# A change to a kernel

A Trainium2 kernel in raw Bass. Each change is traced through the code before it is run; then its result is given, and at the end why.

## The inputs

From the reference program:

~~~python
kernel_name = 'mk_cond_seq_d4_seqx_r8_0c1cfa'
~~~

The reference program's inputs, by name, type and shape:

~~~text
x: float32 [2, 512, 128]
cond_1024: float32 [2, 128]
fside_1x1xSxS_0: float32 [1, 1, 512, 512]
L0_cond_norm_g: float32 [128]
L0_cond_norm_b: float32 [128]
L0_cond_Wq: float32 [128, 128]
L0_cond_bq: float32 [128]
L0_cond_Wk: float32 [128, 128]
L0_cond_bk: float32 [128]
L0_cond_Wv: float32 [128, 128]
L0_cond_bv: float32 [128]
L0_cond_emb_W: float32 [128, 256]
L0_cond_emb_b: float32 [256]
L0_cond_sn_g: float32 [128]
L0_cond_sn_b: float32 [128]
L0_cond_out_W: float32 [128, 128]
L0_cond_out_b: float32 [128]
L1_cond_ada_w: float32 [128, 768]
L1_cond_ada_b: float32 [768]
L1_cond_ssm_w1: float32 [128, 128]
L1_cond_ssm_b1: float32 [128]
L1_cond_ssm_w2: float32 [128, 128]
L1_cond_ssm_b2: float32 [128]
L1_cond_ff_w1: float32 [128, 256]
L1_cond_ff_b1: float32 [256]
L1_cond_ff_w2: float32 [256, 128]
L1_cond_ff_b2: float32 [128]
L2_cond_norm1_g: float32 [128]
L2_cond_norm1_b: float32 [128]
L2_cond_Wq: float32 [128, 128]
L2_cond_Wk: float32 [128, 128]
L2_cond_Wv: float32 [128, 128]
L2_cond_Wo: float32 [128, 128]
L2_cond_norm2_g: float32 [128]
L2_cond_norm2_b: float32 [128]
L2_cond_W1: float32 [128, 512]
L2_cond_W2: float32 [512, 128]
L2_cond_ada_W: float32 [128, 768]
L2_cond_ada_b: float32 [768]
L3_cond_qkv_w: float32 [384, 128]
L3_cond_q_bias: float32 [128]
L3_cond_v_bias: float32 [128]
L3_cond_scale_mul: float32 [1, 16, 1, 1]
L3_cond_proj_w: float32 [128, 128]
L3_cond_proj_b: float32 [128]
L3_cond_fc1_w: float32 [512, 128]
L3_cond_fc1_b: float32 [512]
L3_cond_fc2_w: float32 [128, 512]
L3_cond_fc2_b: float32 [128]
L3_cond_ada_w: float32 [768, 128]
L3_cond_ada_b: float32 [768]
~~~

## The kernel

This version passes the check below. Parts that the changes do not touch are left out, as marked.

~~~python
from contextlib import ExitStack
import numpy as np
import concourse.bass as bass
from concourse import mybir
ALU = mybir.AluOpType
ACT = mybir.ActivationFunctionType
AX = mybir.AxisListType
F32 = mybir.dt.float32
F32R = mybir.dt.float32r
P = 128
B, T, H, DH = 2, 512, 16, 8
# ... lines 12 to 22 stand in the diff
LN_STATE = [0, None, 1, 2, 3, 4, 5, 6]
NMOD = 20
# ... lines 25 to 35 stand in the diff
_at = 0
for _name, _n in [("modb", NMOD), ("g", 2 * NLN), ("b", 2 * NLN), ("outb", 2 * NUP), ("eps", NLN), ("bk", 1),
# ... lines 38 to 44 stand in the diff
    (5, 4, "l2_a", "l2_b", None, ACT.Gelu, 4),
    (7, 4, "l3_a", "l3_b", "l3_a", ACT.Gelu_apprx_tanh, 6),
]
def build(nc, xT, loads, bias_q, bias_k, const_rows, out):
    ctx = ExitStack()
    with ctx:
        def sb(name, shape, dt=F32):
            return ctx.enter_context(nc.sbuf_tensor(name, shape, dt))
        def sem(name):
            return ctx.enter_context(nc.semaphore(name))
        wt, load_of = {}, {}
# ... lines 56 to 64 left out
        vec = wt["vec"]
        ones, ident, blocks, sumsel = wt["ones"], wt["ident"], wt["blocks"], wt["sumsel"]
# ... lines 67 to 81 left out
        gate = sb("gate", [P, NUP, B])
        gate_b = sb("gate_b", [P, NUP, B])
        qs = sb("qs", [P, B, T])
        qd = hid[:, 0]
        qe = hid[:, 1]
# ... lines 87 to 99 stand in the diff
        ql = [hid[:, 2 + t].bitcast(F32R) for t in range(2)]
        vx = sb("vx", [P, NG, TT, HG, SP])
# ... lines 102 to 121 stand in the diff
        ld_w = [sem(f"ld_w{n}") for n in range(len(W_LOADS))]
        ld_bq, ld_bk = sem("ld_bias_q"), sem("ld_bias_k")
        s_silc, s_modmm, s_mod, s_modok = sem("silu_cond"), sem("mod_products"), sem("mod_steps"), sem("mods_ready")
        s_x, s_xb = sem("x_ready"), sem("x_plus_bias")
# ... lines 126 to 128 left out
        s_q0, s_k0, s_v0 = sem("l0_q"), sem("l0_k"), sem("l0_v")
        s_qstep, s_qd, s_qe, s_qp = sem("l0_q_steps"), sem("l0_q_shifted"), sem("l0_q_exp"), sem("l0_q_probs")
        s_kstep, s_kb, s_ke = sem("l0_k_steps"), sem("l0_k_shift"), sem("l0_k_exp")
        s_vtok, s_ktT, s_ktok, s_ctx, s_ctxm, s_qTp, s_qT, s_y, s_ysb, s_silh, s_o0 = (
            sem(n) for n in ("l0_v_ready", "l0_k_turned", "l0_k_tokens", "l0_ctx", "l0_ctx_ready", "l0_q_turned",
                             "l0_q_features", "l0_y", "l0_y_ready", "l0_silu", "l0_out"))
# ... lines 135 to 148 stand in the diff
            if k == 0:
                eng.wait_ge(ld_x[b], 16)
            else:
                eng.wait_ge(s_x, 2 * (k - 1) + b + 1)
        def loaded(eng, name):
# ... lines 154 to 159 stand in the diff
            at += 2 * m[1]
        up_of_mlp = {m[6]: n for n, m in enumerate(MLPS)}
        block = ctx.enter_context(nc.Block())
        @block.sync
        def _(sp):
            sp.dma_start(state[0][:, 0, :], xT[:, 0, :]).then_inc(ld_x[0], 16)
            sp.dma_start(tiles[0][:], loads[0]).then_inc(ld_w[0], 16)
# ... lines 167 to 174 stand in the diff
                for t, value in enumerate("qk"):
                    sp.dma_start(scratch[a, value][:, :, SPLIT:SHIFT, :].rearrange("i j r n -> (i j) r n"),
                                 const_rows[t]).then_inc(s_rows, 16)
            for a in range(2):
                s = att[a]
                for b in range(B):
                    for t in range(2):
                        sp.wait_ge(s["lo"], 2 * b + t + 1)
                        rows = [(qh, 0), (qh, 1), (ql, 2)] if t == 0 else [(qh, 0), (ql, 1), (qh, 2)]
                        for half, r in rows:
# ... lines 185 to 216 stand in the diff
            sp.wait_ge(s_out, 16 * B)
        @block.tensor
        def _(pe):
            mm = nc.tensor.matmul
            def norm(n):
                for b in range(B):
                    if LN_STATE[n] is None:
                        pe.wait_ge(s_ysb, b + 1)
                        src = ysb
                    else:
                        x_ready(pe, LN_STATE[n], b)
                        src = state[LN_STATE[n] % 2]
                    mm(ps[:, b, :], ones, src[:, b, :], start=True, stop=True).then_inc(s_mean, 1)
                for b in range(B):
                    pe.wait_ge(s_sq, nth(n, b))
                    mm(ps[:, 2 + b, :], ones, sq[:, b, :], start=True, stop=True).then_inc(s_var, 1)
            def mlp(m):
                n, nb, w1, w2, _, _, _ = MLPS[m]
                base = mlp_base[m]
                for b in range(B):
# ... lines 237 to 242 stand in the diff
                for b in range(B):
                    for j in range(nb):
                        pe.wait_ge(s_hid, base + b * nb + j + 1)
                        last = mm(ps[:, b, :], w(w2, j * P), hid[:, j, b, :], start=(j == 0), stop=(j == nb - 1))
# ... lines 247 to 300 stand in the diff
                        if b == 0:
                            loaded(pe, "l2_q")
                        for n, name in enumerate(("l2_q", "l2_qr", "l2_k", "l2_kr")):
# ... lines 304 to 306 left out
                        for t in range(TT):
                            last = mm(ps[:, b, t * P:(t + 1) * P], xm[:, b, t * P:(t + 1) * P], w("l2_v"),
                                      start=True, stop=True)
                        last.then_inc(s["v_mm"], 1)
                else:
                    for b in range(B):
# ... lines 313 to 315 left out
                        for t in range(TT):
                            last = mm(ps[:, b, t * P:(t + 1) * P], xm[:, b, t * P:(t + 1) * P], w("l3_v"),
                                      start=True, stop=True)
                        last.then_inc(s["v_mm"], 1)
# ... lines 320 to 350 stand in the diff
            for j in range(NMOD):
                if j == 2:
                    loaded(pe, "mod")
                wj = w("mod0", j * P) if j < 2 else w("mod", (j - 2) * P)
                last = mm(ps[:, 7, 2 * j:2 * j + 2], wj, silc[:], start=True, stop=True)
            last.then_inc(s_modmm, 1)
            for b in range(B):
                pe.wait_ge(s_ln, nth(0, b))
                for t in range(TT):
                    last = mm(ps[:, 4 + b, t * P:(t + 1) * P], xm[:, b, t * P:(t + 1) * P], w("l0_q"), start=True, stop=True)
                last.then_inc(s_q0, 1)
                for t in range(TT):
                    last = mm(ps[:, b, t * P:(t + 1) * P], xm[:, b, t * P:(t + 1) * P], w("l0_v"), start=True, stop=True)
# ... lines 364 to 371 left out
            for b in range(B):
                pe.wait_ge(s_ktok, b + 1)
                pe.wait_ge(s_vtok, b + 1)
                for t in range(TT):
                    last = mm(ps[:, b, 0:P], ktok[:, b, t * P:(t + 1) * P], vtok[:, b, t * P:(t + 1) * P],
                              start=(t == 0), stop=(t == TT - 1))
                last.then_inc(s_ctx, 1)
            for b in range(B):
                pe.wait_ge(s_qp, b + 1)
                for t in range(TT):
                    last = nc.tensor.transpose(ps[:, 4 + b, t * P:(t + 1) * P], qp[:, b, t * P:(t + 1) * P], ident)
                last.then_inc(s_qTp, 1)
            for b in range(B):
                pe.wait_ge(s_qT, b + 1)
                pe.wait_ge(s_ctxm, b + 1)
                mm(ps[:, 2 + b, :], ctxm[:, b, :], qT[:, b, :], start=True, stop=True).then_inc(s_y, 1)
            norm(1)
            for b in range(B):
                pe.wait_ge(s_silh, b + 1)
# ... lines 391 to 396 stand in the diff
            attention(0)
            norm(5)
            mlp(2)
            norm(6)
            loaded(pe, "l3_q")
            attention(1)
            norm(7)
            mlp(3)
# ... lines 405 to 411 stand in the diff
                    if LN_STATE[n] is None:
                        dv.wait_ge(s_ysb, b + 1)
# ... lines 414 to 419 stand in the diff
                    V.tensor_tensor(xn[:, b, :], xc[:, b, :], rstd[:, b, :], ALU.mult).then_inc(s_xnn, 1)
                    dv.wait_ge(s_xnn, nth(n, b))
                    V.tensor_scalar(xm[:, b, :], xn[:, b, :], ln_a[:, n, b:b + 1], ln_b[:, n, b:b + 1],
                                    ALU.mult, ALU.add).then_inc(s_ln, 1)
# ... lines 424 to 437 left out
                V.tensor_tensor(ql[t][:, b, :], src, qh[t][:, b, :].bitcast(F32), ALU.subtract).then_inc(s["lo"], 1)
            def attention(a):
# ... lines 440 to 444 left out
                            V.tensor_tensor(dst[:, b, :], ps[:, 4 + n, :], wt[name], ALU.mult).then_inc(s["rot"], 1)
# ... lines 446 to 450 left out
                            V.tensor_tensor(dst, x1[:, b, :], x2[:, b, :], ALU.add).then_inc(s["qf"], 1)
# ... lines 452 to 459 left out
                else:
# ... lines 461 to 472 left out
                        V.tensor_scalar((lnv, rstd)[t][:, b, :], ps[:, 4 + n, :], 1e-24, None, ALU.max).then_inc(s["t2"], 1)
                    for n in range(4):
                        b, t = n // 2, n % 2
                        dv.wait_ge(s["nrm"], n + 1)
                        src = (xn, qs)[t][:, b, :]
                        dv.wait_ge(s["rot"], n + 1)
# ... lines 479 to 497 stand in the diff
                            if i >= 2:
                                dv.wait_ge(s["m_turned"], i - 1)
                            m = mx[i % 2][:].rearrange("p (q j) -> p q j", q=TT)
                            V.tensor_scalar(nmx[i % 2][:, :, 0, :], m, -1.0, None, ALU.mult).then_inc(s["nm_hi"], 1)
                            dv.wait_ge(s["nm_hi"], i + 1)
# ... lines 503 to 512 stand in the diff
            V.tensor_copy(gate[:, 0, :], wt["cond"]).then_inc(s_modok, 1)
            V.tensor_copy(identr[:], ident).then_inc(s_idr, 1)
            dv.wait_ge(s_modok, 2)
            norm(0)
# ... lines 517 to 552 left out
            for b in range(B):
                dv.wait_ge(s_v0, b + 1)
                dv.wait_ge(s_var, nth(0, b))
                V.tensor_tensor(vtok[:, b, :].rearrange("p (t n) -> p t n", t=TT),
                                ps[:, b, :].rearrange("p (t n) -> p t n", t=TT),
                                wt["l0_bv"].unsqueeze(1).to_broadcast([P, TT, P]), ALU.add).then_inc(s_vtok, 1)
            for b in range(B):
# ... lines 560 to 569 stand in the diff
                dv.wait_ge(s_kstep, b + 5)
                dv.wait_ge(s_ctx, b + 1)
                V.scalar_tensor_tensor(out=ctxm[:, b, :], in0=ps[:, b, 0:P], scalar=kmx[:, b, 0:1], in1=blocks,
                                       op0=ALU.mult, op1=ALU.mult).then_inc(s_ctxm, 1)
            for b in range(B):
                dv.wait_ge(s_qTp, b + 1)
                V.tensor_copy(qT[:, b, :], ps[:, 4 + b, :]).then_inc(s_qT, 1)
# ... lines 577 to 593 stand in the diff
            update(4, s_m2, 4)
            norm(6)
            attention(1)
            update(5, att[1]["proj"], 0)
# ... lines 598 to 600 left out
        def _(act):
            A = nc.scalar.activation
            def log_exp_table():
                nc.scalar.preload_act_table_set("natural_log_exp_and_others")
            def norm(n):
                log_exp_table()
                for b in range(B):
                    act.wait_ge(s_xc, nth(n, b))
                    A(sq[:, b, :], xc[:, b, :], ACT.Square).then_inc(s_sq, 1)
                for b in range(B):
                    act.wait_ge(s_var, nth(n, b))
                    A(lnv[:, b, :], ps[:, 2 + b, :], ACT.Ln, bias=v1("eps", n)).then_inc(s_lnv, 1)
                    act.wait_ge(s_lnv, nth(n, b))
                    A(rstd[:, b, :], lnv[:, b, :], ACT.Exp, scale=-0.5).then_inc(s_rstd, 1)
# ... lines 615 to 622 left out
            def attention(a):
# ... lines 624 to 629 left out
                else:
# ... lines 631 to 646 left out
                    for n in range(4):
                        b, t = n // 2, n % 2
                        act.wait_ge(s["t1"], 5 + n)
                        A((xc, sq)[t][:, b, :], (xc, sq)[t][:, b, :], ACT.Ln).then_inc(s["t1"], 1)
                        act.wait_ge(s["t1"], 10 + n)
                        A((lnv, rstd)[t][:, b, :], (xc, sq)[t][:, b, :], ACT.Exp, scale=-1.0).then_inc(s["nrm"], 1)
                    for n in range(4):
# ... lines 654 to 691 stand in the diff
            for b in range(B):
                act.wait_ge(s_kb, b + 1)
                A(ke[:, b, :], ps[:, 2 + b, :], ACT.Exp, bias=kmx[:, b, 2:3], accum_out=kmx[:, b, 3:4]).then_inc(s_ke, 1)
# ... lines 695 to 722 left out
        def _(gp):
            G = nc.gpsimd
# ... lines 725 to 731 left out
            G.tensor_scalar(qmul[:, 0:1], v1("scale"), float(np.log(100.0)), None, ALU.min).then_inc(s_idr, 1)
            def biased(k):
                for b in range(B):
                    x_ready(gp, k, b)
                    G.tensor_scalar(state_b[:, b, :], state[k % 2][:, b, :], gate_b[:, k, b:b + 1], None,
# ... lines 737 to 756 stand in the diff
            biased(2)
            attention(0)
            biased(5)
            attention(1)
            biased(6)
def kernel(**inputs):
# ... lines 763 to 772 left out
    inv = 1.0 / 10000.0 ** (np.arange(0, DH, 2, dtype=f) / f(DH))
# ... lines 774 to 788 left out
    mod = np.stack([E[l][:, j] for l, j in order], 1)
# ... lines 790 to 792 left out
        return np.stack([c for c in cols for _ in range(B)], 1)
    vec = np.zeros((P, NVEC), f)
# ... lines 795 to 805 left out
    put("l1_c", d["L1_cond_ff_b1"].reshape(2, P).T)
    put("l3_a", d["L3_cond_fc1_b"].reshape(4, P).T)
    put("l3_bq", d["L3_cond_q_bias"])
    put("scale", np.repeat(d["L3_cond_scale_mul"].reshape(H), DH))
# ... lines 810 to 821 stand in the diff
        "l1_a": d["L1_cond_ssm_w1"], "l1_b": d["L1_cond_ssm_w2"], "l1_c": d["L1_cond_ff_w1"], "l1_d": blocked(d["L1_cond_ff_w2"]),
        "cos": cos, "sin": sin, "qcos": cos * root, "qsin": sin * root,
        "l2_q": d["L2_cond_Wq"], "l2_qr": d["L2_cond_Wq"][:, turn], "l2_k": d["L2_cond_Wk"], "l2_kr": d["L2_cond_Wk"][:, turn],
        "l2_v": d["L2_cond_Wv"], "l2_o": strips(d["L2_cond_Wo"]), "l2_a": d["L2_cond_W1"], "l2_b": blocked(d["L2_cond_W2"]),
        "l3_q": qkv[:, :P], "l3_k": qkv[:, P:2 * P], "l3_v": qkv[:, 2 * P:], "l3_bv": wide(d["L3_cond_v_bias"]),
        "l3_o": strips(d["L3_cond_proj_w"].T), "l3_a": d["L3_cond_fc1_w"].T, "l3_b": blocked(d["L3_cond_fc2_w"].T),
# ... lines 828 to 841 left out
~~~

## The check

Each version is built for the chip and then run in the instruction-level simulator with its race detector on. The run must end, and the outputs must be finite and agree with the reference within bounds. A version can fail by a data race, a semaphore race, a deadlock, NaN or inf, wrong values, a read of memory that it has not written, or a refusal by the build. The simulator fills memory that was never written with NaN and refuses most reads of bytes that still belong to an earlier tile. The race detector takes semaphore waits and drains, with what follows from them, as order. Queue order serves between TensorE's matmuls and transposes, except in the row-tile case below; on another engine it does not order a compute instruction's write after an earlier compute instruction's read, whatever the distance. It also counts as data races, when nothing orders them, two engines on one PSUM bank and 32-partition quadrant, reads included; two matmuls from different row tiles of one tiling mode into one bank and quadrant; and two Pool instructions in which different Q7 cores both read or both write the same 16 partitions, the cores being counted from each operand's start partition. A wait on an engine's compute instruction covers its earlier compute instructions. Most reads of SBUF or PSUM bytes last written under another tensor's name are refused, padding included.

## Change 1, to the kernel above

~~~diff
--- before.py
+++ after.py
@@ -12,11 +12,15 @@
 TT = T // P
 HG = 4
 NG = B * H // HG
+NE = NG * HG * TT
 GB = H // HG
 SP = 32
 SPLIT = 3 * DH
 SHIFT = SPLIT + 2
 RING = 3
+DVE_HEADS = (1, 2, 3)
+BOUND, MARGIN = 75.0, 5.0
+BANKS = 3
 LAG = 24
 LN_EPS = [1e-5, 1e-5, 1e-6, 1e-6, 1e-5, 1e-5, 1e-6, 1e-6]
 NLN = len(LN_EPS)
@@ -25,11 +29,11 @@
 NUP = 7
 NO_BIAS = (3, 4)
 W_LOADS = [
-    [("ones", 128), ("cond", 2), ("vec", 200), ("mod0", 256), ("ident", 128), ("blocks", 128), ("l0_q", 128),
+    [("ones", 128), ("cond", 2), ("scales", 16), ("vec", 100), ("mod0", 256), ("ident", 128), ("blocks", 128), ("l0_q", 128),
      ("l0_k", 128), ("l0_v", 128), ("l0_bq", 128), ("l0_bv", 128), ("l0_o", 128)],
     [("mod", 18 * 128), ("l1_a", 128), ("l1_b", 128), ("l1_c", 256), ("l1_d", 256)],
     [("cos", 512), ("sin", 512), ("qcos", 512), ("qsin", 512), ("l2_q", 128), ("l2_qr", 128), ("l2_k", 128),
-     ("l2_kr", 128), ("l2_v", 128), ("l2_o", 512), ("sumsel", 128), ("l2_a", 512), ("l2_b", 512)],
+     ("l2_kr", 128), ("l2_v", 128), ("l2_o", 512), ("sumsel", HG), ("l2_a", 512), ("l2_b", 512)],
     [("l3_q", 128), ("l3_k", 128), ("l3_v", 128), ("l3_bv", 128), ("l3_o", 512), ("l3_a", 512), ("l3_b", 512)],
 ]
 VEC = {}
@@ -38,7 +42,7 @@
                   ("l1_a", 1), ("l1_c", 2), ("l2_a", 0), ("l3_a", 4), ("l3_bq", 1), ("scale", 1)]:
     VEC[_name] = _at
     _at += _n
-NVEC = 200
+NVEC = 100
 MLPS = [
     (2, 1, "l1_a", "l1_b", "l1_a", ACT.Gelu, 1),
     (3, 2, "l1_c", "l1_d", "l1_c", ACT.Gelu_apprx_tanh, 2),
@@ -87,13 +91,11 @@
         qp = hid[:, 2]
         qmx = sb("qmx", [P, B, TT * H])
         qsum = sb("qsum", [P, B, TT * H])
-        qrec = sb("qrec", [P, B, TT * H])
         kmx = sb("kmx", [P, B, 4])
         ke = hid[:, 3]
         ktok = lnv
         vtok = sq
         qT = rstd
-        ctxm = sb("ctxm", [P, B, P])
         ysb = qs
         silh = xc
         qh = [hid[:, t].bitcast(F32R) for t in range(2)]
@@ -102,20 +104,27 @@
         qg = [sb(f"qg{u}", [P, T], F32R) for u in range(RING)]
         kg = [sb(f"kg{u}", [P, HG, T], F32R) for u in range(RING)]
         vg = [sb(f"vg{u}", [P, TT, HG, SP]) for u in range(2)]
+        diag = vg[0][:, :, :, :].rearrange("p t j n -> p (t j n)")
         mx = [sb(f"mx{u}", [P, TT * HG]) for u in range(2)]
         nmx = [sb(f"nmx{u}", [P, TT, 2, HG], F32R) for u in range(2)]
         mrow = [sb(f"mrow{u}", [HG * 2, T], F32R) for u in range(2)]
         prob = [sb(f"prob{n}", [P, 2, T]) for n in range(4)]
         osb = [sb(f"osb{u}", [P, T]) for u in range(2)]
+        inv = [sb(f"inv{u}", [P, TT * HG]) for u in range(2)]
         orec = [sb(f"orec{u}", [P, T]) for u in range(2)]
         onorm = hid[:, :, :, :].rearrange("p a b t -> p (a b) t")
         junk = [sb(f"junk{n}", [P, T]) for n in range(2)]
+        ctxm = junk[0][:, 0:B * P].rearrange("p (b n) -> p b n", b=B)
         bq_sb = wt["mod"][:, 0:TT * T].rearrange("p (q n) -> p q n", q=TT)
         bk_hi = sb("bias_k_hi", [P, TT, T], F32R)
         bk_lo = sb("bias_k_lo", [P, TT, T], F32R)
-        bk_sb = prob
+        bk_all = sb("bias_k", [P, TT, T])
+        bk_sb = [bk_all[:, t, :] for t in range(TT)]
         identr = sb("identr", [P, P], F32R)
         qmul = sb("qmul", [P, 2])
+        flag = sb("flag", [1, 1], mybir.dt.int32)
+        smax = sb("smax", [1, 1])
+        bmax = sb("bmax", [P, 2 * TT])
         scratch = {(a, t): nc.dram_tensor(f"split_{t}{a}", [NG, HG, SHIFT, T], F32).ap() for a in range(2) for t in "qk"}
         ps = ctx.enter_context(nc.psum_tensor("ps", [P, 8, T], F32))
         ld_x = [sem(f"ld_x{b}") for b in range(B)]
@@ -135,14 +144,22 @@
         s_rows = sem("rows_written")
         s_ones, s_idr, s_bks = sem("ones_rows"), sem("ident_rounded"), sem("bias_split")
         att = []
-        for a in range(2):
+        for a in range(3):
             att.append({n: sem(f"{n}{a}") for n in (
-                "qkv", "rot", "qsum", "hi", "lo", "split_w0", "split_w1", "v_mm", "v_ready", "stage0", "stage1", "stage2",
-                "mrow_in0", "mrow_in1", "a_score", "a_max", "nm_hi", "nm_lo", "m_turned", "m_row", "b_score", "b_exp", "pv", "o_copied",
-                "o_sum", "o_log", "o_rec", "o_norm", "v_group", "proj", "t1", "t2", "qf", "nrm")})
+                "stage0", "stage1", "stage2", "mrow_in0", "mrow_in1", "a_score", "a_max", "nm_hi", "nm_lo", "m_turned",
+                "m_row", "b_raw", "b_score", "b_exp", "pv", "o_copied", "o_sum", "o_inv", "o_spread", "o_rec", "o_norm", "v_group")})
+            if a < 2:
+                att[a] |= {n: sem(f"{n}{a}") for n in (
+                    "qkv", "rot", "qsum", "hi", "lo", "split_w0", "split_w1", "v_mm", "v_ready", "proj", "t1", "t2", "qf",
+                    "nrm")}
+        BOUNDED = 2
+        s_flag0, s_flag, s_bmax, s_bshift, s_bdiag, s_bspread = (
+            sem(n) for n in ("flag_max", "flag", "bias_max", "bias_shift_spread", "bias_diag", "bias_shifted"))
         s_out = sem("out_written")
         def w(name, a=0, n=P):
             return wt[name][:, a:a + n]
+        def prob_of(e):
+            return prob[e % 8 // 2][:, e % 2, :]
         def v1(name, k=0):
             return vec[:, VEC[name] + k:VEC[name] + k + 1]
         def x_ready(eng, k, b):
@@ -154,6 +171,13 @@
             eng.wait_ge(ld_w[load_of[name]], 16)
         def nth(n, b):
             return 2 * n + b + 1
+        def by_bound(eng, program):
+            eng.wait_ge(s_flag, 1)
+            unbounded = eng.value_load(flag[0:1, 0:1], min_val=0, max_val=1)
+            with eng.If(unbounded == 0):
+                program(BOUNDED)
+            with eng.Else():
+                program(1)
         mlp_base, at = [], 0
         for m in MLPS:
             mlp_base.append(at)
@@ -167,8 +191,7 @@
             sp.dma_start(state[0][:, 1, :], xT[:, 1, :]).then_inc(ld_x[1], 16)
             for n in range(1, len(W_LOADS)):
                 sp.dma_start(tiles[n][:], loads[n]).then_inc(ld_w[n], 16)
-            for t in range(TT):
-                sp.dma_start(bk_sb[t][:, 0, :], bias_k[:, t, :]).then_inc(ld_bk, 16)
+            sp.dma_start(bk_all[:], bias_k).then_inc(ld_bk, 16)
             sp.wait_ge(s_modmm, 1)
             sp.dma_start(bq_sb, bias_q).then_inc(ld_bq, 16)
             for a in range(2):
@@ -185,32 +208,38 @@
                             dst = scratch[a, "qk"[t]][b * GB:(b + 1) * GB, :, r * DH:(r + 1) * DH, :]
                             sp.dma_start(dst.rearrange("g j d n -> (g j) d n"),
                                          half[t][:, b, :].bitcast(F32)).then_inc(s[f"split_w{b}"], 16)
-                def stage(i):
-                    if i >= RING:
-                        sp.wait_ge(s["b_score"], 8 * (i - RING + 1))
-                    for j in range(HG):
-                        rows = slice(SP * j, SP * j + SHIFT)
-                        sp.dma_start(qg[i % RING][rows, :].bitcast(F32), scratch[a, "q"][i, j]).then_inc(s[f"stage{i % RING}"], 16)
-                        sp.dma_start(kg[i % RING][rows, j, :].bitcast(F32), scratch[a, "k"][i, j]).then_inc(s[f"stage{i % RING}"], 16)
-                def stage_m(i):
-                    sp.wait_ge(s["m_row"], i + 1)
-                    for t in range(2):
-                        sp.dma_start(qg[i % RING][SPLIT + t::SP, :].bitcast(F32),
-                                     mrow[i % 2][t * HG:(t + 1) * HG, :].bitcast(F32)).then_inc(s[f"mrow_in{i % 2}"], 16)
+                def groups(v):
+                    s = att[v]
+                    def stage(i):
+                        if i >= RING:
+                            sp.wait_ge(s["b_raw"], 16 * (i - RING + 1))
+                        for j in range(HG):
+                            rows = slice(SP * j, SP * j + SHIFT)
+                            done = s[f"stage{i % RING}"]
+                            sp.dma_start(qg[i % RING][rows, :].bitcast(F32), scratch[a, "q"][i, j]).then_inc(done, 16)
+                            sp.dma_start(kg[i % RING][rows, j, :].bitcast(F32), scratch[a, "k"][i, j]).then_inc(done, 16)
+                    def stage_m(i):
+                        sp.wait_ge(s["m_row"], i + 1)
+                        for t in range(2):
+                            sp.dma_start(qg[i % RING][SPLIT + t::SP, :].bitcast(F32),
+                                         mrow[i % 2][t * HG:(t + 1) * HG, :].bitcast(F32)).then_inc(s[f"mrow_in{i % 2}"], 16)
+                    stage(0)
+                    stage(1)
+                    if v != BOUNDED:
+                        stage_m(0)
+                    for i in range(NG):
+                        if i + 2 < NG:
+                            stage(i + 2)
+                        if v != BOUNDED and i + 1 < NG:
+                            stage_m(i + 1)
                 sp.wait_ge(s["split_w0"], 16 * 6)
+                sp.wait_ge(s["split_w1"], 16 * 6)
                 sp.wait_ge(s_rows, 64)
                 if a == 0:
                     sp.wait_ge(s_ones, 6)
-                stage(0)
-                stage(1)
-                stage_m(0)
-                for i in range(NG):
-                    if i == 0:
-                        sp.wait_ge(s["split_w1"], 16 * 6)
-                    if i + 2 < NG:
-                        stage(i + 2)
-                    if i + 1 < NG:
-                        stage_m(i + 1)
+                    groups(0)
+                else:
+                    by_bound(sp, groups)
             for b in range(B):
                 x_ready(sp, NUP, b)
                 sp.dma_start(out[:, b, :], state[NUP % 2][:, b, :]).then_inc(s_out, 16)
@@ -237,6 +266,8 @@
                     pe.wait_ge(s_ln, nth(n, b))
                     for j in range(nb):
                         c = b * nb + j
+                        if m == 1 and c == 3:
+                            pe.wait_ge(s_bks, TT)
                         if c >= 4:
                             pe.wait_ge(s_hid, base + c - 3)
                         mm(ps[:, 4 + c % 4, :], w(w1, j * P), xm[:, b, :], start=True, stop=True).then_inc(s_m1, 1)
@@ -247,54 +278,106 @@
                     last.then_inc(s_m2, 1)
             def attention(a):
                 s = att[a]
-                def a_pair(k):
-                    for n in range(2 * k, 2 * k + 2):
+                def softmax(v):
+                    s = att[v]
+                    ring = 2 * BANKS if v == BOUNDED else BANKS
+                    def a_block(n):
                         i, qt, j = n // 16, n % 16 // 4, n % 4
                         if n % 16 == 0:
                             pe.wait_ge(s[f"stage{i % RING}"], 2 * HG * 16 * (i // RING + 1))
-                        if n >= 2:
-                            pe.wait_ge(s["a_max"], n - 1)
-                        mm(ps[:, 4 + n % 2, :], qg[i % RING][:, qt * P:(qt + 1) * P], kg[i % RING][:, j, :],
+                        if n >= BANKS:
+                            pe.wait_ge(s["a_max"], n - BANKS + 1)
+                        mm(ps[:, BANKS + n % BANKS, :], qg[i % RING][:, qt * P:(qt + 1) * P], kg[i % RING][:, j, :],
                            start=True, stop=True).then_inc(s["a_score"], 1)
-                def turn_max(i):
-                    pe.wait_ge(s["nm_lo"], i + 1)
-                    if i >= 3:
-                        pe.wait_ge(s["o_log"], i - 2)
-                    for qt in range(TT):
-                        last = nc.tensor.transpose(ps[0:2 * HG, 7, qt * P:(qt + 1) * P],
-                                                   nmx[i % 2][:, qt, :, :].rearrange("p t j -> p (t j)").bitcast(F32),
-                                                   ident)
-                    last.then_inc(s["m_turned"], 1)
-                def scores(c):
-                    i, kt, p = c // 8, c % 8 // 2, c % 2
-                    if c % 8 == 0:
-                        pe.wait_ge(s[f"mrow_in{i % 2}"], 32 * (i // 2 + 1))
-                    if c >= 2:
-                        pe.wait_ge(s["b_exp"], c - 1)
-                    for j in (2 * p, 2 * p + 1):
-                        last = mm(ps[:, 2 * (c % 2) + j % 2, :], kg[i % RING][:, j, kt * P:(kt + 1) * P], qg[i % RING][:],
-                                  start=True, stop=(a == 0))
-                    if a == 1:
-                        for j in range(2):
+                    def turn_max(i):
+                        pe.wait_ge(s["nm_lo"], i + 1)
+                        if i >= 1:
+                            pe.wait_ge(s["m_row"], i)
+                        if i >= 2:
+                            pe.wait_ge(s["o_inv"], i - 1)
+                        for qt in range(TT):
+                            last = nc.tensor.transpose(ps[0:2 * HG, 7, qt * P:(qt + 1) * P],
+                                                       nmx[i % 2][:, qt, :, :].rearrange("p t j -> p (t j)").bitcast(F32),
+                                                       ident)
+                        last.then_inc(s["m_turned"], 1)
+                    def score(e):
+                        i, kt, j = e // 16, e % 16 // 4, e % 4
+                        if e % 16 == 0:
+                            if v == BOUNDED:
+                                pe.wait_ge(s[f"stage{i % RING}"], 2 * HG * 16 * (i // RING + 1))
+                            else:
+                                pe.wait_ge(s[f"mrow_in{i % 2}"], 32 * (i // 2 + 1))
+                        if e >= ring:
+                            pe.wait_ge(s["b_exp"], e - ring + 1)
+                        biased = v == 1 or v == BOUNDED and j not in DVE_HEADS
+                        last = mm(ps[:, e % ring, :], kg[i % RING][:, j, kt * P:(kt + 1) * P], qg[i % RING][:],
+                                  start=True, stop=not biased)
+                        if biased:
                             for half in (bk_hi, bk_lo):
-                                last = mm(ps[:, 2 * (c % 2) + j, :], identr[:], half[:, kt, :], start=False,
-                                          stop=(half is bk_lo))
-                    last.then_inc(s["b_score"], 1)
-                def values(n):
-                    i, kt = n // TT, n % TT
-                    pe.wait_ge(s["b_exp"], 2 * n + 2)
-                    if kt == 0:
-                        pe.wait_ge(s["v_group"], i + 1)
+                                last = mm(ps[:, e % ring, :], identr[:], half[:, kt, :], start=False, stop=(half is bk_lo))
+                        last.then_inc(s["b_raw"], 1)
+                    def values(n):
+                        i, kt = n // TT, n % TT
+                        pe.wait_ge(s["b_exp"], 4 * n + 4)
+                        if kt == 0:
+                            pe.wait_ge(s["v_group"], i + 1)
+                            if i >= 1:
+                                pe.wait_ge(s["o_copied"], i)
+                        for j in range(HG):
+                            last = mm(ps[SP * j:SP * (j + 1), 6, :], vg[i % 2][:, kt, j, :], prob_of(4 * n + j),
+                                      start=(kt == 0), stop=(kt == TT - 1))
+                        last.then_inc(s["pv"], 1)
+                    def turn_sums(i):
+                        pe.wait_ge(s["o_copied"], i + 1)
                         if i >= 1:
-                            pe.wait_ge(s["o_copied"], i)
-                    for j in range(HG):
-                        last = mm(ps[SP * j:SP * (j + 1), 6, :], vg[i % 2][:, kt, j, :],
-                                  prob[(2 * n + j // 2) % 4][:, j % 2, :], start=(kt == 0), stop=(kt == TT - 1))
-                    last.then_inc(s["pv"], 1)
-                def sums(i):
-                    pe.wait_ge(s["o_copied"], i + 1)
-                    pe.wait_ge(s["m_row"], min(i + 3, NG))
-                    mm(ps[:, 7, :], sumsel, osb[i % 2][:], start=True, stop=True).then_inc(s["o_sum"], 1)
+                            pe.wait_ge(s["o_rec"], i)
+                        if v != BOUNDED:
+                            pe.wait_ge(s["m_row"], min(i + 2, NG))
+                        for qt in range(TT):
+                            last = mm(ps[:, 7, qt * HG:(qt + 1) * HG], osb[i % 2][:, qt * P:(qt + 1) * P], sumsel,
+                                      start=True, stop=True)
+                        last.then_inc(s["o_sum"], 1)
+                    def spread(i):
+                        pe.wait_ge(s["o_inv"], i + 1)
+                        if v != BOUNDED:
+                            pe.wait_ge(s["m_row"], min(i + 3, NG))
+                        for qt in range(TT):
+                            for j in range(HG):
+                                wide = inv[i % 2][:, qt * HG + j:qt * HG + j + 1].to_broadcast([P, SP])
+                                last = mm(ps[SP * j:SP * (j + 1), 7, qt * P:(qt + 1) * P], wide, ident, start=True, stop=True)
+                        last.then_inc(s["o_spread"], 1)
+                    if v != BOUNDED:
+                        for n in range(LAG):
+                            if n == 20:
+                                turn_max(0)
+                            a_block(n)
+                    back = ring + 3
+                    for e in range(NE + back - 2):
+                        i = e // 16
+                        if e < NE:
+                            score(e)
+                        if v != BOUNDED and e + LAG < NE:
+                            a_block(e + LAG)
+                        if e >= back and (e - back) % 4 == 0:
+                            values((e - back) // 4)
+                        if v != BOUNDED and e % 16 == 11 and i + 1 < NG:
+                            turn_max(i + 1)
+                        if e % 16 == (15 if v == BOUNDED else 6) and 1 <= i < NG:
+                            turn_sums(i - 1)
+                        if v != BOUNDED and e % 16 == 14 and 1 <= i < NG:
+                            spread(i - 1)
+                        if v == BOUNDED and e % 16 == 3 and 2 <= i < NG:
+                            spread(i - 2)
+                    if v == BOUNDED:
+                        spread(NG - 2)
+                    turn_sums(NG - 1)
+                    spread(NG - 1)
+                    for b in range(B):
+                        for g in range(GB):
+                            pe.wait_ge(s["o_norm"], b * GB + g + 1)
+                            last = mm(ps[:, b, :], w(("l2_o", "l3_o")[a], g * P), onorm[:, b * GB + g, :],
+                                      start=(g == 0), stop=(g == GB - 1))
+                        last.then_inc(att[a]["proj"], 1)
                 if a == 0:
                     for b in range(B):
                         pe.wait_ge(s_ln, nth(4, b))
@@ -320,31 +403,10 @@
                     for n in range(4):
                         pe.wait_ge(s["t1"], n + 1)
                         mm(ps[:, 4 + n, :], blocks, (xc, sq)[n % 2][:, n // 2, :], start=True, stop=True).then_inc(s["qsum"], 1)
-                for k in range(LAG // 2):
-                    if k == 10:
-                        turn_max(0)
-                    a_pair(k)
-                for c in range(8 * NG + 3):
-                    i = c // 8
-                    if c < 8 * NG:
-                        scores(c)
-                        if 2 * c + LAG < 16 * NG:
-                            a_pair(c + LAG // 2)
-                    if c % 2 == 1 and c >= 3:
-                        values((c - 3) // 2)
-                    if c % 8 == 5 and i + 1 < NG:
-                        turn_max(i + 1)
-                    if c % 8 == 3 and i >= 1 and c < 8 * NG:
-                        pass
-                    if c % 8 == 7 and i >= 1:
-                        sums(i - 1)
-                sums(NG - 1)
-                for b in range(B):
-                    for g in range(GB):
-                        pe.wait_ge(s["o_norm"], b * GB + g + 1)
-                        last = mm(ps[:, b, :], w(("l2_o", "l3_o")[a], g * P), onorm[:, b * GB + g, :],
-                                  start=(g == 0), stop=(g == GB - 1))
-                    last.then_inc(s["proj"], 1)
+                if a == 0:
+                    softmax(0)
+                else:
+                    by_bound(pe, softmax)
             loaded(pe, "ones")
             pe.wait_ge(s_silc, 1)
             norm(0)
@@ -391,6 +453,8 @@
                 mm(ps[:, b, :], w("l0_o"), silh[:, b, :], start=True, stop=True).then_inc(s_o0, 1)
             norm(2)
             mlp(0)
+            pe.wait_ge(s_bdiag, TT)
+            mm(ps[:, 7, :], ones, diag, start=True, stop=True).then_inc(s_bspread, 1)
             norm(3)
             mlp(1)
             norm(4)
@@ -405,7 +469,7 @@
         @block.vector
         def _(dv):
             V = nc.vector
-            def norm(n):
+            def norm(n, meanwhile=None):
                 for b in range(B):
                     dv.wait_ge(s_mean, nth(n, b))
                     src = ysb if LN_STATE[n] is None else state[LN_STATE[n] % 2]
@@ -414,6 +478,8 @@
                     else:
                         x_ready(dv, LN_STATE[n], b)
                     V.tensor_tensor(xc[:, b, :], src[:, b, :], ps[:, b, :], ALU.subtract).then_inc(s_xc, 1)
+                if meanwhile:
+                    meanwhile()
                 for b in range(B):
                     dv.wait_ge(s_rstd, nth(n, b))
                     dv.wait_ge(s_xc, nth(n, b))
@@ -479,19 +545,19 @@
                         V.scalar_tensor_tensor(out=src, in0=src, scalar=(qmul[:, 1:2], 1.0)[t], in1=(lnv, rstd)[t][:, b, :],
                                                op0=ALU.mult, op1=ALU.mult).then_inc(s["qf"], 1)
                         split_pair(s, b, t, src, s["qf"], n + 1)
-                def maxima(k):
-                    for n in range(2 * k, 2 * k + 2):
+                def softmax(v):
+                    s = att[v]
+                    def maximum(n):
                         i, c = n // 16, n % 16
-                        if c == 0 and i >= 2:
-                            dv.wait_ge(s["nm_lo"], i - 1)
                         dv.wait_ge(s["a_score"], n + 1)
                         dst = mx[i % 2][:, c:c + 1]
-                        if a == 0:
-                            V.tensor_reduce(dst, ps[:, 4 + n % 2, :], AX.X, ALU.max).then_inc(s["a_max"], 1)
+                        bank = ps[:, BANKS + n % BANKS, :]
+                        if v == 0:
+                            V.tensor_reduce(dst, bank, AX.X, ALU.max).then_inc(s["a_max"], 1)
                         else:
                             if n >= 2:
                                 dv.wait_ge(s["a_max"], n - 1)
-                            V.tensor_tensor_reduce(junk[n % 2][:], ps[:, 4 + n % 2, :], bq_sb[:, c // 4, :], 1.0, -3e38,
+                            V.tensor_tensor_reduce(junk[n % 2][:], bank, bq_sb[:, c // 4, :], 1.0, -3e38,
                                                    ALU.add, ALU.max, dst).then_inc(s["a_max"], 1)
                         if c == 15:
                             dv.wait_ge(s["a_max"], n + 1)
@@ -503,10 +569,60 @@
                             V.scalar_tensor_tensor(out=nmx[i % 2][:, :, 1, :], in0=m, scalar=-1.0,
                                                    in1=nmx[i % 2][:, :, 0, :].bitcast(F32), op0=ALU.mult,
                                                    op1=ALU.subtract).then_inc(s["nm_lo"], 1)
-                if a == 1:
-                    dv.wait_ge(ld_bq, 16)
-                for k in range(8 * NG):
-                    maxima(k)
+                    def invert(i):
+                        dv.wait_ge(s["o_sum"], i + 1)
+                        if i >= 2:
+                            dv.wait_ge(s["o_spread"], i - 1)
+                        V.reciprocal(inv[i % 2][:], ps[:, 7, 0:TT * HG]).then_inc(s["o_inv"], 1)
+                    if v != BOUNDED:
+                        for n in range(NE):
+                            maximum(n)
+                            if n % 16 == 2 and n // 16 >= 3:
+                                invert(n // 16 - 3)
+                        for i in range(NG - 3, NG):
+                            invert(i)
+                    else:
+                        for e in range(NE):
+                            if e % 16 == 1 and e // 16 >= 2:
+                                invert(e // 16 - 2)
+                            if e % 4 in DVE_HEADS:
+                                bank = ps[:, e % (2 * BANKS), :]
+                                dv.wait_ge(s["b_raw"], e + 1)
+                                V.tensor_tensor(bank, bank, bk_sb[e % 16 // 4][:, :], ALU.add).then_inc(s["b_score"], 1)
+                        invert(NG - 2)
+                        invert(NG - 1)
+                if a == 0:
+                    softmax(0)
+                else:
+                    by_bound(dv, softmax)
+            def bias_shift():
+                dv.wait_ge(ld_bq, 16)
+                V.tensor_reduce(bmax[:, 0:TT], bq_sb, AX.X, ALU.max).then_inc(s_bmax, 1)
+                dv.wait_ge(s_bmax, 1)
+                V.tensor_scalar(bmax[:, TT:], bmax[:, 0:TT], -MARGIN, None, ALU.add).then_inc(s_bmax, 1)
+                dv.wait_ge(s_bmax, 2)
+                for t in range(TT):
+                    V.tensor_scalar(diag[:, t * P:(t + 1) * P], ident, bmax[:, TT + t:TT + t + 1], float(P),
+                                    ALU.mult, ALU.mult).then_inc(s_bdiag, 1)
+                for t in range(TT):
+                    V.tensor_scalar(bq_sb[:, t, :], bq_sb[:, t, :], bmax[:, TT + t:TT + t + 1], None,
+                                    ALU.subtract).then_inc(s_bshift, 1)
+            def bias_shift_k():
+                dv.wait_ge(s_bspread, 1)
+                dv.wait_ge(ld_bk, 16)
+                for t in range(TT):
+                    V.tensor_tensor(bk_sb[t], bk_sb[t], ps[:, 7, :], ALU.subtract).then_inc(s_bks, 1)
+            def bias_split():
+                for t in range(TT):
+                    dv.wait_ge(s_bks, t + 1)
+                    V.tensor_copy(bk_hi[:, t, :], bk_sb[t]).then_inc(s_bks, 1)
+                for t in range(TT):
+                    dv.wait_ge(s_bks, TT + t + 1)
+                    V.tensor_tensor(bk_lo[:, t, :], bk_sb[t], bk_hi[:, t, :].bitcast(F32), ALU.subtract).then_inc(s_bks, 1)
+            dv.wait_ge(ld_w[0], 16)
+            V.tensor_reduce(smax[:], wt["scales"][0:1, :], AX.X, ALU.max).then_inc(s_flag0, 1)
+            dv.wait_ge(s_flag0, 1)
+            V.tensor_scalar(flag[:], smax[:], float(np.log(BOUND)), None, ALU.is_gt).then_inc(s_flag, 1)
             dv.wait_ge(ld_w[0], 16)
             V.tensor_copy(ln_a[:, 0, :], vec[:, VEC["g"]:VEC["g"] + 2]).then_inc(s_modok, 1)
             V.tensor_copy(ln_b[:, 0, :], vec[:, VEC["b"]:VEC["b"] + 2]).then_inc(s_modok, 1)
@@ -560,10 +676,10 @@
                 dv.wait_ge(s_qe, b + 1)
                 V.tensor_reduce(qsum[:, b, :], qe[:, b, :].rearrange(h8, d=DH), AX.X, ALU.add).then_inc(s_qstep, 1)
                 dv.wait_ge(s_qstep, 2 * b + 5)
-                V.reciprocal(qrec[:, b, :], qsum[:, b, :]).then_inc(s_qstep, 1)
+                V.reciprocal(qsum[:, b, :], qsum[:, b, :]).then_inc(s_qstep, 1)
                 dv.wait_ge(s_qstep, 2 * b + 6)
                 V.tensor_tensor(qp[:, b, :].rearrange(h8, d=DH), qe[:, b, :].rearrange(h8, d=DH),
-                                qrec[:, b, :].unsqueeze(2).to_broadcast([P, TT * H, DH]), ALU.mult).then_inc(s_qp, 1)
+                                qsum[:, b, :].unsqueeze(2).to_broadcast([P, TT * H, DH]), ALU.mult).then_inc(s_qp, 1)
             for b in range(B):
                 dv.wait_ge(s_ke, b + 1)
                 V.reciprocal(kmx[:, b, 0:1], kmx[:, b, 3:4]).then_inc(s_kstep, 1)
@@ -577,17 +693,11 @@
             dv.wait_ge(s_modok, 6)
             norm(1)
             update(0, s_o0, 0)
-            norm(2)
+            norm(2, bias_shift)
             update(1, s_m2, 0)
-            norm(3)
+            norm(3, bias_shift_k)
             update(2, s_m2, 2)
-            norm(4)
-            for t in range(TT):
-                dv.wait_ge(ld_bk, 16 * TT)
-                V.tensor_copy(bk_hi[:, t, :], bk_sb[t][:, 0, :]).then_inc(s_bks, 1)
-            for t in range(TT):
-                dv.wait_ge(s_bks, t + 1)
-                V.tensor_tensor(bk_lo[:, t, :], bk_sb[t][:, 0, :], bk_hi[:, t, :].bitcast(F32), ALU.subtract).then_inc(s_bks, 1)
+            norm(4, bias_split)
             attention(0)
             update(3, att[0]["proj"], 0)
             norm(5)
@@ -654,38 +764,51 @@
                         b, t = n // 2, n % 2
                         act.wait_ge(s["qf"], n + 1)
                         A(qh[t][:, b, :], (xn, qs)[t][:, b, :], ACT.Copy).then_inc(s["hi"], 1)
-                def m_row(i):
-                    act.wait_ge(s["m_turned"], i + 1)
-                    if i >= 2:
-                        act.wait_ge(s[f"mrow_in{i % 2}"], 32 * (i // 2))
-                    A(mrow[i % 2][:], ps[0:2 * HG, 7, :], ACT.Copy).then_inc(s["m_row"], 1)
-                def copy_o(i):
-                    act.wait_ge(s["pv"], TT * (i + 1))
-                    if i >= 2:
-                        act.wait_ge(s["o_norm"], i - 1)
-                    A(osb[i % 2][:], ps[:, 6, :], ACT.Copy).then_inc(s["o_copied"], 1)
-                def invert(i):
-                    act.wait_ge(s["o_sum"], i + 1)
-                    if i >= 2:
-                        act.wait_ge(s["o_norm"], i - 1)
-                    A(orec[i % 2][:], ps[:, 7, :], ACT.Ln).then_inc(s["o_log"], 1)
-                    act.wait_ge(s["o_log"], i + 1)
-                    A(orec[i % 2][:], orec[i % 2][:], ACT.Exp, scale=-1.0).then_inc(s["o_rec"], 1)
-                m_row(0)
-                for c in range(8 * NG):
-                    i = c // 8
-                    act.wait_ge(s["b_score"], c + 1)
-                    if c >= 4:
-                        act.wait_ge(s["pv"], (c - 4) // 2 + 1)
-                    A(prob[c % 4][:], ps[:, 2 * (c % 2):2 * (c % 2) + 2, :], ACT.Exp).then_inc(s["b_exp"], 1)
-                    if c % 8 == 1 and i >= 1:
-                        copy_o(i - 1)
-                    if c % 8 == 5 and i + 1 < NG:
-                        m_row(i + 1)
-                    if c % 8 == 7 and i >= 1:
-                        invert(i - 1)
-                copy_o(NG - 1)
-                invert(NG - 1)
+                def softmax(v):
+                    s = att[v]
+                    ring = 2 * BANKS if v == BOUNDED else BANKS
+                    def m_row(i):
+                        act.wait_ge(s["m_turned"], i + 1)
+                        if i >= 2:
+                            act.wait_ge(s[f"mrow_in{i % 2}"], 32 * (i // 2))
+                        A(mrow[i % 2][:], ps[0:2 * HG, 7, :], ACT.Copy).then_inc(s["m_row"], 1)
+                    def copy_o(i):
+                        act.wait_ge(s["pv"], TT * (i + 1))
+                        if i >= 2:
+                            act.wait_ge(s["o_norm"], i - 1)
+                        A(osb[i % 2][:], ps[:, 6, :], ACT.Copy).then_inc(s["o_copied"], 1)
+                    def copy_rec(i):
+                        act.wait_ge(s["o_spread"], i + 1)
+                        if i >= 2:
+                            act.wait_ge(s["o_norm"], i - 1)
+                        A(orec[i % 2][:], ps[:, 7, :], ACT.Copy).then_inc(s["o_rec"], 1)
+                    if v != BOUNDED:
+                        m_row(0)
+                    for e in range(NE):
+                        i = e // 16
+                        if v == BOUNDED and e % 4 in DVE_HEADS:
+                            act.wait_ge(s["b_score"], e // 4 * 3 + e % 4)
+                        else:
+                            act.wait_ge(s["b_raw"], e + 1)
+                        if e >= 8:
+                            act.wait_ge(s["pv"], (e - 8) // 4 + 1)
+                        A(prob_of(e), ps[:, e % ring, :], ACT.Exp).then_inc(s["b_exp"], 1)
+                        if e % 16 == (7 if v == BOUNDED else 4) and i >= 1:
+                            copy_o(i - 1)
+                        if v != BOUNDED and e % 16 == 12 and i + 1 < NG:
+                            m_row(i + 1)
+                        if v != BOUNDED and e % 16 == 15 and i >= 1:
+                            copy_rec(i - 1)
+                        if v == BOUNDED and e % 16 == 6 and i >= 2:
+                            copy_rec(i - 2)
+                    if v == BOUNDED:
+                        copy_rec(NG - 2)
+                    copy_o(NG - 1)
+                    copy_rec(NG - 1)
+                if a == 0:
+                    softmax(0)
+                else:
+                    by_bound(act, softmax)
             loaded(act, "cond")
             A(silc[:], wt["cond"], ACT.Silu).then_inc(s_silc, 1)
             norm(0)
@@ -737,20 +860,25 @@
                                     ALU.add).then_inc(s_xb, 1)
             def attention(a):
                 s = att[a]
-                def group(i):
-                    gp.wait_ge(s["v_ready"], TT * (1 + i // GB))
-                    if i >= 2:
-                        gp.wait_ge(s["pv"], TT * (i - 1))
-                    G.tensor_copy(vg[i % 2][:], vx[:, i]).then_inc(s["v_group"], 1)
+                def softmax(v):
+                    s = att[v]
+                    def group(i):
+                        gp.wait_ge(att[a]["v_ready"], TT * (1 + i // GB))
+                        if i >= 2:
+                            gp.wait_ge(s["pv"], TT * (i - 1))
+                        G.tensor_copy(vg[i % 2][:], vx[:, i]).then_inc(s["v_group"], 1)
+                    group(0)
+                    group(1)
+                    for i in range(NG):
+                        gp.wait_ge(s["o_rec"], i + 1)
+                        G.tensor_tensor(onorm[:, i, :], osb[i % 2][:], orec[i % 2][:], ALU.mult).then_inc(s["o_norm"], 1)
+                        if i + 2 < NG:
+                            group(i + 2)
                 if a == 0:
                     gp.wait_ge(s_ones, 8)
-                group(0)
-                group(1)
-                for i in range(NG):
-                    gp.wait_ge(s["o_rec"], i + 1)
-                    G.tensor_tensor(onorm[:, i, :], osb[i % 2][:], orec[i % 2][:], ALU.mult).then_inc(s["o_norm"], 1)
-                    if i + 2 < NG:
-                        group(i + 2)
+                    softmax(0)
+                else:
+                    by_bound(gp, softmax)
             gp.wait_ge(s_modok, 6)
             biased(0)
             biased(1)
@@ -810,12 +938,12 @@
     def wide(row):
         return np.tile(row[None], (P, 1))
     blk = np.kron(np.eye(H, dtype=f), np.ones((DH, DH), f))
-    sel = np.zeros((P, P), f)
+    sel = np.zeros((P, HG), f)
     for j in range(HG):
-        sel[SP * j + DH, SP * j:SP * (j + 1)] = 1
+        sel[SP * j + DH, j] = 1
     qkv = d["L3_cond_qkv_w"].T
     parts = {
-        "ones": np.full((P, P), 1.0 / P, f), "cond": d["cond_1024"].T, "vec": vec, "mod0": mod[:, 0:2].reshape(P, -1),
+        "ones": np.full((P, P), 1.0 / P, f), "cond": d["cond_1024"].T, "scales": wide(d["L3_cond_scale_mul"].reshape(H)), "vec": vec, "mod0": mod[:, 0:2].reshape(P, -1),
         "mod": mod[:, 2:].reshape(P, -1), "ident": np.eye(P, dtype=f), "blocks": blk, "sumsel": sel,
         "l0_q": d["L0_cond_Wq"], "l0_k": d["L0_cond_Wk"], "l0_v": d["L0_cond_Wv"], "l0_bq": wide(d["L0_cond_bq"]),
         "l0_bv": wide(d["L0_cond_bv"]), "l0_o": d["L0_cond_out_W"],
~~~

### Trace

1. The hunks in order.
- Constants: `NE` = 8·4·4 = 128, `DVE_HEADS`, `BOUND`, `MARGIN`, `BANKS` = 3.
- Loads: `scales` (16 columns) added, `vec` 200 to 100, `sumsel` 128 to 4.
- Buffers: `qrec` and `ctxm` dropped, with `ctxm` now a view of `junk[0]`. `diag` is a view of `vg[0]`. `inv`, `bk_all`, `flag`, `smax`, `bmax` are new.
- Semaphores: a third set `att[2]`; new `b_raw`, `o_inv`, `o_spread`; `by_bound` added.
- SP: `groups(v)`, with both split waits first.
- PE: scores in banks 0-2 (0-5 when bounded), a-blocks in 3-5, values in 6, bank 7 shared. `mlp(1)` gets a wait and a bias spread goes to bank 7.
- DVE: `maximum`, `invert`, in-place bias add, `bias_shift`, `bias_shift_k`, `bias_split`, flag.
- ACT: one exp per bank, `copy_rec`. Pool: set `v`. Host: `sel` [P,4], `scales`.

2. Does `vec` fit in 100? 20+16+16+14+8+1 = 75, then 1+2+0+4+1+1 = 9, so 84. It fits. Semaphores: 22·3 + 14·2 = 94 against 68 before; with the several dozen others printed this stays below the 256 on the core, of which some are reserved.

3. Space, since 8 KiB is added. Loads are 6104+12288+16912+8192 = 43496 bytes. Taking 4096 for each [P,B,T] tensor: states and `state_b` 12288, `hid` 16384, xc/xn/xm/sq/lnv/rstd 24576, `qs` 4096, `vx` 16384, `qg` 6144, `kg` 24576, `vg` 4096, `mx`/`nmx` 384, `mrow` 4096, `prob` 16384, `osb` 4096, `inv` 128, `orec` 4096, `junk` 4096, three bias arrays 24576, `identr` 512, `qmx`/`qsum` 1024. The sum is 211432, plus some 600 of small tensors. The Trainium skill's SBUF page leaves about 208 KiB = 212992. It fits by roughly 900 bytes if lines 67 to 81 hold no further large tensor; those lines are left out. This stays a risk.

4. Flag. `smax` reduces `wt["scales"][0:1, :]` after `ld_w[0]`; `s_flag0` is waited; `flag` gets 0 or 1 as int32. Each engine waits `s_flag` 1 before `value_load`. Is the bound sound? Scores stay within 75 and the bias maximum is 5, so exp(80)·512 is about 2.8e37, finite; the reciprocal 3.5e-38 is still normal.

5. Bias shift. The `bmax` halves are ordered by `s_bmax` 1 and 2. `diag` = ident·bmax·128, and `ones` is 1/128, so bank 7 column n holds the shift of query n on every partition. PE waits `s_bdiag` 4. `bias_shift_k` waits `s_bspread` and `ld_bk` 16. Can `mlp(1)` overwrite bank 7 early? Its c = 3 targets bank 7 and waits `s_bks` 4. `mlp(0)` uses only banks 4 and 5 for its first products and 0 and 1 for its second. `bias_split` waits t+1, then 4+t+1, matching increments 1-4 and 5-8. `bq_sb` is overwritten after `s_bmax` 2, so after its reduce. Pool writes `vg[0]` only after `v_ready`, which follows PE's later value products. These close.

6. The removed wait `nm_lo` i-1 before reuse of `mx[i % 2]`. Is the write at n = 32 unordered with the group 0 negations at n = 15? With v = 0, DVE waits `a_score` 33; that a-block waited `a_max` 30, whose instruction follows group 0's `nm_lo`. With v = 1 it also waits `a_max` 31. Covered.

7. Unbounded bank 7, group i. e=6: `turn_sums(i-1)` waits `o_rec` i-1 and `m_row` i+1. e=11: `turn_max(i+1)` waits `m_row` i+1 and `o_inv` i. e=14: `spread(i-1)` waits `o_inv` i and `m_row` i+2. Every overwrite follows the previous reader. Deadlock? `o_inv` i comes from `invert(i-1)`, issued after `maximum(16i+34)`; PE has issued a-block 16i+35 at e=11. One block to spare. For i = 6, all 128 a-blocks are issued by e=103 and `turn_max(7)` comes at 107, with `invert(5)` in the tail needing `turn_sums(5)` from e=102. Closed. `m_row(i+1)` on ACT follows exp 16i+12, and PE has issued score 16i+14 before `spread`.

8. Unbounded values: `back` = 6, n=31 at e=130, inside 0..131. `values(4i)` at 16i+6 waits `o_copied` i; ACT copies after exp 16i+4, waiting `pv` 4i, issued at 16i+2. Tail: `copy_rec(6)` at e=127 needs `spread(6)` at e=126; then `turn_sums(7)`, `spread(7)`. It progresses.

9. Bounded: ring 6, back 9, n=31 at e=133, inside 0..134. exp(e) needs `pv` (e-8)//4+1, issued by PE e+1 at latest, and score(e+1) needs only `b_exp` e-4. `b_score` target e//4·3+e%4 gives 1,2,3,4 for e=1,2,3,5, matching three adds per four. Score(e) waits exp(e-6), which waited the DVE add. `values(4i)` at 16i+9 needs `copy_o(i-1)` after exp 16i+7, whose `pv` 4i is issued at 16i+5.

10. Bounded bank 7: `turn_sums(i-2)` at 16(i-1)+15, `invert(i-2)` at DVE 16i+1, `spread(i-2)` at 16i+3, `copy_rec(i-2)` at ACT 16i+6, `turn_sums(i-1)` at 16i+15 waiting `o_rec` i-1. Tail: spread 6, `copy_rec(6)`, `copy_o(7)`, sums 7, invert 7, spread 7. ACT's order agrees.

11. Bounded score(0..5) enters banks 0-5 with only a stage wait. Are earlier readers done? SP staged after both `split_w`, which follow DVE's last `lo`, which follows ACT's `hi`. The value copies sit in left-out lines, but on either DVE or ACT they precede these, since the softmax code follows `hi`/`lo` directly. Closed. The rows at `SPLIT` are refilled by `stage`, from the same constants the a-blocks used before the maxima were put in.

12. Staging: slot reuse waits `b_raw` 16(i-2), the last score of group i-3; a-blocks of that group came earlier on PE. Stage counts 128 per use match 8 DMAs.

13. Operands. The in-place add has one PSUM input and fp32 output, legal by the Trainium skill's PSUM page. `sumsel` [P,4] gives [queries,4] at columns qt·4; `inv` column qt·4+j broadcast to 32 columns against `ident` gives inv[n] on partitions 32j..32j+31. Indices agree. K is 128 throughout, so no row tiles differ. A zero-step stationary operand is not addressed by the skill. `ctxm` in `junk[0]` is overwritten only in the attentions, long after PE's read.

14. No fault is established. The riskiest access is bank 7's reuse, closed by `o_rec`, `o_inv` and `m_row`; the remaining doubts are the thin space margin and the branch and broadcast forms. The forecast is a pass.

Verdict before the run: it passes the check (chance of passing: 79 in 100).

### Result

The version passed the check.

## Why change 1 passed

A near version deadlocked:

~~~text
DeadlockException: Deadlock detected!
simulate(): machine quiescent with 29 timeline(s) still parked — deadlock:
  Core 0: PE waits for ACT, ACT waits for PE.
  The program has branches, so an instruction said to be still to come may never run.
  Core 0: PE is stuck at I-727 (Matmult, kernel.py:324): o_copied0 (Sem165) is 0 and must be >= 1. ACT I-4507 (Activation, kernel.py:744) would add 1, but comes 2 instructions after I-4504, where ACT is 
~~~

From that version to this one (the hunks that bear on the fault; 9 others are left out):

~~~diff
--- before.py
+++ after.py
@@ -761,12 +794,16 @@
                             act.wait_ge(s["pv"], (e - 8) // 4 + 1)
                         A(prob_of(e), ps[:, e % ring, :], ACT.Exp).then_inc(s["b_exp"], 1)
-                        if e % 16 == 7 and i >= 1:
+                        if e % 16 == (7 if v == BOUNDED else 4) and i >= 1:
                             copy_o(i - 1)
                         if v != BOUNDED and e % 16 == 12 and i + 1 < NG:
                             m_row(i + 1)
-                        if e % 16 == 15 and i >= 1:
-                            invert(i - 1)
+                        if v != BOUNDED and e % 16 == 15 and i >= 1:
+                            copy_rec(i - 1)
+                        if v == BOUNDED and e % 16 == 6 and i >= 2:
+                            copy_rec(i - 2)
+                    if v == BOUNDED:
+                        copy_rec(NG - 2)
                     copy_o(NG - 1)
-                    invert(NG - 1)
+                    copy_rec(NG - 1)
                 if a == 0:
                     softmax(0)
~~~

The place that bears on the fault is the order of `copy_o` between PE and ACT when `v != BOUNDED`. Here `back` is 6, so PE meets `values(4i)` at e = 16i+6. That call waits `pe.wait_ge(s["o_copied"], i)`, and by then PE has issued scores only up to 16i+6.

ACT must therefore reach `copy_o(i-1)` with those scores alone. The line `if e % 16 == (7 if v == BOUNDED else 4) and i >= 1:` puts it after exp 16i+4, which needs `b_raw` 16i+5. The copy's own wait, `pv` 4i, was met by `values(4i-1)` at 16i+2.

The near version copied at 7 in every variant. For i = 1, PE stops at e = 22 with `o_copied0` 0. ACT needs `b_raw` 24 for exp 23 before the copy, and score 23 sits behind PE's wait. The message says the same: PE waits for `o_copied0`, and the ACT Activation that would add 1 comes 2 instructions after the one where ACT is stuck. That ACT stands at exp 23 is worked out from the code; the message is cut off there.

Residue 7 is safe in the bounded program, where `back` is 9: `values(4i)` comes at 16i+9, after score 16i+7. The rule comes from the code: each engine works its own stream in order, so a wait must be met by work ahead of it on the other stream.

On a chip. No chip run of this version is shown, and a pass in the simulator leaves that open.

The trace in hindsight. The forecast was right. Step 8 decided it: it set `values(4i)` at 16i+6 against the copy "after exp 16i+4", with `pv` 4i issued at 16i+2. Step 9 did the same for the bounded program. Step 14 named bank 7's reuse as the riskiest access, while the near run broke on the `copy_o` place. Step 3 rested on left-out lines 67 to 81, step 11 on the left-out value copies and constant rows. The result settles that the space suffices, and that the build takes the branches and the broadcast stationary operand. Step 4 tested only the upper side of the bound; the smallest row sum, about exp(5-75), is also a normal number. Which of the two branches the check's inputs took is not shown.

To carry over. When a change to a software-pipelined loop shifts one engine's consumer by a step count such as `back`, recompute for each variant the last producer index issued before every cross-engine wait. Then check that the other engine reaches the awaited increment with that index or less.
